# A change to a kernel

A Trainium2 kernel in raw Bass. Each change is traced through the code before it is run; then its result is given, and at the end why.

## The inputs

The reference program's inputs, by name, type and shape:

~~~text
x: float32 [2, 1024, 256]
ctx_1024: float32 [2, 154, 256]
fside_Bx16xSxS2_0: float32 [2, 16, 1024, 154]
mask_Bx16xSxS2_bk1: bool [2, 16, 1024, 154]
L0_attn_W_to: float32 [128, 256]
L0_attn_log_decay: float32 [64]
L0_attn_frequencies: float32 [64]
L0_attn_W_from: float32 [256, 128]
L0_attn_ln1_g: float32 [256]
L0_attn_ln1_b: float32 [256]
L0_attn_ln3_g: float32 [256]
L0_attn_ln3_b: float32 [256]
L0_attn_W_ffn1: float32 [1024, 256]
L0_attn_b_ffn1: float32 [1024]
L0_attn_W_ffn2: float32 [256, 1024]
L0_attn_b_ffn2: float32 [256]
L0_xattn_Wq: float32 [256, 256]
L0_xattn_bq: float32 [256]
L0_xattn_Wk: float32 [256, 256]
L0_xattn_bk: float32 [256]
L0_xattn_Wv: float32 [256, 256]
L0_xattn_bv: float32 [256]
L0_xattn_Wo: float32 [256, 256]
L0_xattn_bo: float32 [256]
L0_ffn_w1: float32 [1024, 256]
L0_ffn_conv_w: float32 [1024, 1, 3]
L0_ffn_conv_b: float32 [1024]
L0_ffn_w2: float32 [256, 1024]
L1_attn_Q: float32 [64, 256, 16]
L1_attn_K: float32 [64, 256, 16]
L1_attn_V: float32 [64, 256, 16]
L1_attn_W: float32 [256, 64, 16]
L1_xattn_q_weights: float32 [256, 16, 64]
L1_xattn_k_weights: float32 [256, 16, 64]
L1_xattn_v_weights: float32 [256, 16, 64]
L1_xattn_g_weights: float32 [256, 16, 64]
L1_xattn_g_bias: float32 [16, 64]
L1_xattn_o_weights: float32 [16, 64, 256]
L1_xattn_o_bias: float32 [256]
L1_ffn_w_gate: float32 [768, 256]
L1_ffn_w_up: float32 [768, 256]
L1_ffn_w_down: float32 [256, 768]
~~~

## The kernel

This version passes the check below. Parts that the changes do not touch are left out, as marked.

~~~python
from contextlib import ExitStack
import numpy as np
import concourse.bass as bass
from concourse import mybir
F32 = mybir.dt.float32
F32R = mybir.dt.float32r
BF16 = mybir.dt.bfloat16
U8 = mybir.dt.uint8
I16 = mybir.dt.int16
U16 = mybir.dt.uint16
ALU = mybir.AluOpType
ACT = mybir.ActivationFunctionType
AX = mybir.AxisListType
P = 128
B, S, D = 2, 1024, 256
# ... lines 16 to 43 left out
    def wait_ge(self, name, value):
        if value > self.met.get(name, 0):
            self.met[name] = value
            self.eng.wait_ge(self.sem(name), value)
# ... lines 48 to 155 left out
        bank, name, value = turn_room(k, L, T)
# ... lines 157 to 204 left out
        bank, half = turn_room(k, L, T)[0], net_half(L, T)
# ... lines 206 to 220 left out
        kind, srcs, dst, bank, by = k.flips[n]
# ... lines 222 to 259 left out
    kind, srcs, dst, bank, by = k.flips[n]
    bank = k.room.get(("flip", n), (bank,))[0]
    return k.PS[:, bank, :] if srcs[0].dtype == F32 else k.PS[:, bank, :].bitcast(BF16), srcs[0].shape[0], srcs[0].shape[1]
def flip_source(k, n):
    kind, srcs, dst, bank, by = k.flips[n]
# ... lines 265 to 545 left out
class Chain:
# ... lines 547 to 551 left out
    def offer(self, passed):
        close = 1 if passed >= 100 else 0
        while self.step and all(s in self.o.number for s in self.needs.get(self.step, ())):
            self.left -= passed
            passed = 0
# ... lines 557 to 570 left out
        for kind, wait in (*(beside if aside(L, t) else alone), ("put", 0)):
# ... lines 572 to 764 left out
        for kind, wait in (("sum", g["sum3"]), ("mean", 0), ("square", 0), ("root", 0), ("shift", g["shift3"]), ("side", 0)):
            yield wait, (kind, 3, T)
    else:
        for kind, wait in (("r", g["r3"]), ("stats", 0), ("aggr", 0), ("unit", 0)):
            yield wait, (kind, 3, T)
def near_tensor(e, w, k):
    sem, at, PS = k.sem, k.order.at, k.PS
# ... lines 772 to 862 left out
    sem, at, PS = k.sem, k.order.at, k.PS
# ... lines 864 to 901 left out
    sem, at, PS = k.sem, k.order.at, k.PS
# ... lines 903 to 1034 left out
    sem, at, PS = k.sem, k.order.at, k.PS
# ... lines 1036 to 1102 left out
    sem, at, PS = k.sem, k.order.at, k.PS
# ... lines 1104 to 1153 left out
    sem, at, a, PS = k.sem, k.order.at, k.a, k.PS
# ... lines 1155 to 1214 left out
    for n, (kind, srcs, dst, bank, by) in enumerate(k.flips):
# ... lines 1216 to 1229 left out
def causal_order(k):
# ... lines 1231 to 1237 left out
    rounds = causal_rounds()
    beside = [[] for _ in rounds]
# ... lines 1240 to 1254 left out
    for n in range(len(rounds)):
# ... lines 1256 to 1267 left out
    n = len(rounds) - 1
# ... lines 1269 to 1272 left out
    for step in o.steps:
# ... lines 1274 to 1289 left out
        for key, name, value in ends:
            if key in k.room:
                continue
# ... lines 1293 to 1296 left out
def tail_order(k):
# ... lines 1298 to 1320 left out
    rounds = len(chains) + 2
    for n in range(rounds):
        o.add(*[step for i, chain in enumerate(chains) if 0 <= n - i < 3 for step in chain[n - i]])
        for _ in range(len(extra) * (n + 1) // rounds - len(extra) * n // rounds):
            o.add(*extra[_ + len(extra) * n // rounds])
# ... lines 1326 to 1338 left out
class Rounds:
    def __init__(self):
        self.tiles = causal_rounds()
        self.before = [sum(len(x) for x in self.tiles[:n]) for n in range(len(self.tiles) + 1)]
    def places(self, n):
        start = 0
        for t, (u, qt) in enumerate(self.tiles[n]):
# ... lines 1346 to 1349 left out
    def passed(self, n, t, h):
        return 2 * self.before[n] + h * len(self.tiles[n]) + t + 1
    def slot(self, n, t=0):
        return n % 2 * 2 + t
def causal_column(n, t):
    tiles = causal_rounds()[n]
    return 1 - t if len(tiles) == 2 and tiles[0][0] == tiles[1][0] else t
# ... lines 1357 to 1359 left out
def causal_tensor(e, w, k):
    sem, at, PS, rounds = k.sem, k.order.at, k.PS, Rounds()
    def cq(u, blk):
        b, pair = u // HP, u % HP
        bank, name, value = k.room["cq", u, blk]
# ... lines 1365 to 1370 left out
        y.then_inc(sem("c.qmm"), 1)
    def ck(u, blk):
        b, pair = u // HP, u % HP
        bank, name, value = k.room["ck", u, blk]
        w.wait_ge(name, value)
        if u == 0:
            w.wait_ge("flip.scalar", k.first["ck"])
            w.wait_ge("ln.put", at("put", 4, 3 + 4 * blk))
        for c in range(DC):
            y = e.matmul(PS[:, bank, :], k.wqkv[1][:, c, pair * P:(pair + 1) * P], k.XT[:, c, b * S + blk * 512:b * S + (blk + 1) * 512], start=c == 0, stop=c == DC - 1)
        y.then_inc(sem("c.kmm"), 1)
    def cv(u, hf):
        b, pair = u // HP, u % HP
        bank, name, value = k.room["cv", u, hf]
        w.wait_ge(name, value)
        if u == 0:
            w.wait_ge("flip.scalar", k.first["cv"])
            w.wait_ge("ln.put", at("put", 4, 3 + 4 * hf))
        for q in range(4):
            t0 = b * S + (hf * 4 + q) * P
            for c in range(DC):
                y = e.matmul(PS[:, bank, q * P:(q + 1) * P], k.XT[:, c, t0:t0 + P], k.wqkv[2][:, c, pair * P:(pair + 1) * P], start=c == 0, stop=c == DC - 1)
        y.then_inc(sem("c.vmm"), 1)
    def cs(n):
        for t, u, qt, start in rounds.places(n):
            w.wait_ge("c.q", at("cq", u, qt // 4))
            w.wait_ge("c.k", at("ck", u, qt // 4))
            c0, c1 = start * P, (start + qt + 1) * P
            for lo in [c0] + ([512] if c0 < 512 < c1 else []):
                hi = min(c1, (lo // 512 + 1) * 512)
                for h in range(2):
                    if n:
                        w.wait_ge("c.exp", rounds.passed(n - 1, (len(rounds.tiles[n - 1]) - 1) * (lo // 512), h))
                    rows_ = slice(h * 64, (h + 1) * 64)
                    y = e.matmul(PS[:, 2 * h + lo // 512, lo % 512:lo % 512 + hi - lo], k.qT[u % 2][rows_, qt * P:(qt + 1) * P], k.kT[u % 2][rows_, lo - c0:hi - c0],
                                 start=True, stop=True, skip_group_check=True)
                    if hi == c1:
                        y.then_inc(sem("c.score"), 1)
    def ct(n):
        starts = [start for *_, start in rounds.places(n)]
        for i, group in enumerate(causal_groups(n)):
            bank, name, value = k.room["ct", n, i]
            w.wait_ge(name, value)
            for q, (h, t, j) in enumerate(group):
                w.wait_ge(("c.normal0", "c.normal1")[h], rounds.before[n] + t + 1)
                y = e.transpose(PS[:, bank, q * P:(q + 1) * P], k.px[n % 2][:, h, (starts[t] + j) * P:(starts[t] + j + 1) * P], k.ident[:, :])
            y.then_inc(sem("c.turn"), 1)
    def cp(n):
        for i in range(len(causal_groups(n))):
            by, m, _ = k.piece["ct", n, i]
            w.wait_ge("c.pT." + by, m)
        w.wait_ge("c.y", n)
        for t, u, qt, start in rounds.places(n):
            w.wait_ge("c.v", at("cv", u, qt // 4))
            c = causal_column(n, t) * P
            for j in range(qt + 1):
                for h in range(2):
                    y = e.matmul(PS[h * 64:(h + 1) * 64, 6, c:c + P], k.V[u % 2][:, j, h * 64:(h + 1) * 64], k.pT[n % 2][:, (1 - h) * BT + start + j, :],
                                 start=j == 0, stop=j == qt, skip_group_check=True)
        y.then_inc(sem("c.pv"), 1)
    def zout(T):
        t, bank = T % BT, T % 2
        w.wait_ge("c.y", ROUNDS * HP // 2 * (T // BT + 1))
        for by in ("scalar", "vector"):
            w.wait_ge("flip." + by, k.turned[by])
        if T < BT:
            bank, name, value = k.room["zout", T]
            w.wait_ge(name, value)
        elif t >= 2:
            w.wait_ge("ln.put", at("put", 5, T - 2))
        for p in range(HP):
            y = e.matmul(PS[:, bank, 0:D], k.YT[:, p, t * P:(t + 1) * P], k.WzT[:, p, :], start=p == 0, stop=p == HP - 1)
        y.then_inc(sem("c.zout"), 1)
    return {"cq": cq, "ck": ck, "cv": cv, "cs": cs, "ct": ct, "cp": cp, "zout": zout}
def causal_scalar(e, w, k):
    sem, at, PS, rounds = k.sem, k.order.at, k.PS, Rounds()
    def cq(u, blk):
        w.wait_ge("c.qmm", at("cq", u, blk))
        w.wait_ge("t2.conv", len(k.conv_pe))
        e.mul(k.qT[u % 2][:, blk * 512:(blk + 1) * 512], PS[:, k.room["cq", u, blk][0], :], -1.0 / 256).then_inc(sem("c.q"), 1)
# ... lines 1451 to 1463 stand in the diff
    def ct(n):
        for i in range(2):
            turned(n, i)
    def ctl(n):
        turned(n, 3)
    def turned(n, i):
        group, (_, _, m) = causal_groups(n)[i], k.piece["ct", n, i]
        w.wait_ge("c.turn", m)
        e.copy(k.pT[n % 2][:, 4 * i:4 * i + len(group), :].rearrange("p b q -> p (b q)"), PS[:, k.room["ct", n, i][0], 0:len(group) * P]).then_inc(sem("c.pT.scalar"), 1)
    def cy(n):
        tiles = rounds.tiles[n]
        (u, qt), (v, low) = tiles[0], tiles[-1]
        w.wait_ge("c.pv", n + 1)
        if len(tiles) == 1:
            e.copy(k.YT[:, u % HP, qt * P:(qt + 1) * P], PS[:, 6, 0:P]).then_inc(sem("c.y"), 1)
            return
        if u == v:
            dst = k.YT[:, u % HP, :].rearrange("p (t q) -> p t q", q=P)[:, low:qt + 1:qt - low, :]
        else:
            dst = k.YT[:, u % HP:v % HP + 1, qt * P:(qt + 1) * P]
        e.copy(dst, PS[:, 6, 0:2 * P].rearrange("p (t q) -> p t q", q=P)).then_inc(sem("c.y"), 1)
    return {"cq": cq, "cs": cs, "ce": ce, "ct": ct, "ctl": ctl, "cy": cy}
def causal_vector(e, w, k):
    sem, at, PS, rounds = k.sem, k.order.at, k.PS, Rounds()
    def wzp():
        w.wait_ge("load.wz", 16)
        for c in range(DC):
            e.tensor_copy(k.wzp[c].rearrange("p (h v) -> p h v", h=H), k.wz[:, c, :].rearrange("p (v h) -> p h v", h=H)).then_inc(sem("wzp"), 1)
    def ck(u, blk):
        w.wait_ge("c.kmm", at("ck", u, blk))
        w.wait_ge("t2.scale", 12)
        e.tensor_copy(k.kT[u % 2][:, blk * 512:(blk + 1) * 512], PS[:, k.room["ck", u, blk][0], :]).then_inc(sem("c.k"), 1)
    def cv(u, hf):
        w.wait_ge("c.vmm", at("cv", u, hf))
        w.wait_ge("t2.scale", 12)
        e.tensor_copy(k.V[u % 2][:, hf * 4:hf * 4 + 4, :].rearrange("p j v -> p (j v)"), PS[:, k.room["cv", u, hf][0], :]).then_inc(sem("c.v"), 1)
    earlier = {}
    def cs(n):
        w.wait_ge("zeroed", 4)
        w.wait_ge("c.exp", 2 * rounds.before[max(n - 1, 0)])
        for h in range(2):
            row = PS[:, 2 * h:2 * h + 2, :].rearrange("p b q -> p (b q)")
            for t, u, qt, start in rounds.places(n):
                slot, mid = rounds.slot(n, t), (start + qt) * P
                last, most = row[:, mid:mid + P], k.cm0[:, h, slot:slot + 1]
                w.wait_ge("c.score", rounds.scored(n, t if mid < 512 else len(rounds.tiles[n]) - 1, h))
                if qt:
                    earlier[n, t, h] = len(earlier) + 1
                    e.tensor_reduce(most, row[:, start * P:mid], AX.X, ALU.min).then_inc(sem("c.before"), 1)
                    w.wait_ge("c.before", earlier[n, t, h])
                e.tensor_tensor_reduce(last, last, k.cmask[:, :], 1.0, most if qt else -NEG, ALU.add, ALU.min, k.cnm[:, h, slot:slot + 1]).then_inc(sem("c.max"), 1)
    def ct(n):
        group, (_, _, m) = causal_groups(n)[2], k.piece["ct", n, 2]
        w.wait_ge("c.turn", m)
        e.tensor_copy(k.pT[n % 2][:, 8:8 + len(group), :].rearrange("p b q -> p (b q)"), PS[:, k.room["ct", n, 2][0], 0:len(group) * P]).then_inc(sem("c.pT.vector"), 1)
    def cn(n, h):
        many, slot = len(rounds.tiles[n]), rounds.slot(n)
        w.wait_ge("c.normal0", rounds.before[max(n - 1, 0)])
        w.wait_ge("c.exp", rounds.passed(n, many - 1, h))
        e.reciprocal(k.crl[:, h, slot:slot + many], k.cl[:, h, slot:slot + many]).then_inc(sem("c.rl"), 1)
        if h == 0:
            return
        w.wait_ge("c.rl", 2 * n + 2)
        for t, u, qt, start in rounds.places(n):
            x = k.px[n % 2][:, 1, start * P:(start + qt + 1) * P]
            e.tensor_scalar(x, x, k.crl[:, 1, slot + t:slot + t + 1], None, ALU.mult).then_inc(sem("c.normal1"), 1)
    def r(L, T):
        w.wait_ge("c.zout", at("zout", T))
        if T in OUTPUTS[LANES:]:
            w.wait_ge("ln.unit", at("unit", 5, OUTPUTS[OUTPUTS.index(T) - LANES]))
        e.scalar_tensor_tensor(k.r4[:, lane_of(5, T), :], PS[:, k.room["zout", T][0] if T < BT else T % 2, 0:D], 1.0 / 16, k.xt(T), ALU.mult, ALU.add).then_inc(sem("ln.r"), 1)
    return {"wzp": wzp, "ck": ck, "cv": cv, "cs": cs, "ct": ct, "cn": cn, "r5": r}
def causal_pool(e, w, k):
    sem, rounds = k.sem, Rounds()
    def setup():
        e.memset(k.cmask[:, :], 0.0).then_inc(sem("zeroed"), 1)
        w.wait_ge("zeroed", 3)
        e.affine_select(out=k.cmask[:, :], in_=k.cmask[:, :], compare_op=ALU.is_ge, fill=-NEG, base=0, pattern=[[-1, P]], channel_multiplier=1).then_inc(sem("zeroed"), 1)
    def cn(n, h):
        if h:
            return
        w.wait_ge("c.rl", 2 * n + 1)
        for t, u, qt, start in rounds.places(n):
            x, slot = k.px[n % 2][:, 0, start * P:(start + qt + 1) * P], rounds.slot(n, t)
# ... lines 1548 to 1636 left out
    sem, at, PS = k.sem, k.order.at, k.PS
# ... lines 1638 to 1661 left out
        bank, name, value = k.xroom["x.query", g, hf]
# ... lines 1663 to 1675 left out
        bank, name, value = k.xroom["x.turn", g, n]
# ... lines 1677 to 1683 left out
        bank, name, value = k.xroom["x.gate", g, hf]
# ... lines 1685 to 1715 left out
    sem, at, PS = k.sem, k.order.at, k.PS
# ... lines 1717 to 1734 left out
        bank = k.xroom["x.gate", g, hf][0]
# ... lines 1736 to 1744 left out
    sem, at, PS = k.sem, k.order.at, k.PS
    def value(b, p0):
        n, h0 = at("x.value", b, p0), p0 // 64
        bank = 6
# ... lines 1749 to 1887 left out
    sem, at, PS = k.sem, k.order.at, k.PS
# ... lines 1889 to 1978 left out
    sem, at, PS = k.sem, k.order.at, k.PS
# ... lines 1980 to 2003 left out
    sem, at, PS = k.sem, k.order.at, k.PS
# ... lines 2005 to 2074 left out
        k.PS = ctx.enter_context(nc.psum_tensor("PS", [P, 8, 512], F32))
        k.X = sb("X", [P, NT * D])
# ... lines 2077 to 2170 left out
~~~

## The check

Each version is built for the chip and then run in the instruction-level simulator with its race detector on. The run must end, and the outputs must be finite and agree with the reference within bounds. A version can fail by a data race, a semaphore race, a deadlock, NaN or inf, wrong values, a read of memory that it has not written, or a refusal by the build. The simulator fills memory that was never written with NaN and refuses most reads of bytes that still belong to an earlier tile.

## Change 1, to the kernel above

~~~diff
--- before.py
+++ after.py
@@ -1451,13 +1451,16 @@
     def cs(n):
         if n >= 2:
             w.wait_ge("c.turn", k.piece["ct", n - 2, len(causal_groups(n - 2)) - 1][2])
-        exps(n, 0)
+        exps(n, 0, (0,))
     def ce(n):
-        exps(n, 1)
-    def exps(n, h):
+        exps(n, 0, (1,))
+        exps(n, 1, (0, 1))
+    def exps(n, h, which):
         row = PS[:, 2 * h:2 * h + 2, :].rearrange("p b q -> p (b q)")
-        w.wait_ge("c.max", rounds.passed(n, len(rounds.tiles[n]) - 1, h))
         for t, u, qt, start in rounds.places(n):
+            if t not in which:
+                continue
+            w.wait_ge("c.max", rounds.passed(n, t, h))
             c0, c1, slot = start * P, (start + qt + 1) * P, rounds.slot(n, t)
             e.activation(k.px[n % 2][:, h, c0:c1], row[:, c0:c1], ACT.Exp, scale=-1.0, bias=k.cnm[:, h, slot:slot + 1],
                          accum_out=k.cl[:, h, slot:slot + 1]).then_inc(sem("c.exp"), 1)
~~~

### Trace

**Step 1, the hunk.** All of it is in `causal_scalar`.
- `cs(n)` now calls `exps(n, 0, (0,))`: head half 0, tile 0 only.
- `ce(n)` now runs `exps(n, 0, (1,))`, then `exps(n, 1, (0, 1))`.
- `exps` skips tiles outside `which`. Its wait moves inside the loop, from `c.max >= passed(n, last, h)` to `passed(n, t, h)`.
- Touched: PSUM banks 2h and 2h+1 (`row`), `k.px`, `k.cnm`, `k.cl`, and semaphores `c.max` and `c.exp`. No shape, tag or operand kind changes.

**Step 2, counts.** `passed` is `2 * self.before[n] + h * len(self.tiles[n]) + t + 1`. In a two-tile round with before = B the targets are 2B+1, 2B+2 (h=0), then 2B+3, 2B+4 (h=1). Vector `cs` loops h outside and t inside, so `c.max` rises in that order. The `c.exp` increments come in the order h0t0, h0t1, h1t0, h1t1, the same as before. In a one-tile round `exps(n, 0, (1,))` emits nothing and the count is still right. Each semaphore has one incrementing engine, so every target has one meaning.

**Step 3, operands of tile t.** Is `k.cnm[:, h, slot]` ready at the lower target? `tensor_tensor_reduce` writes it and carries the `c.max` increment for (h, t), so the value and the masked `last` block of that tile have landed. The `px` overwrite is still guarded by the `c.turn` wait in `cs(n)`, which comes first on this queue. By bytes, tile 0's exp is sound.

**Step 4, tensor writes after an earlier exp.** `cs` on the tensor engine waits `c.exp` for `(len - 1) * (lo // 512)`: tile 0's exp for the lower bank, the last tile's for the upper. The lower bank's guard means that the second tile never lies below column 512. The upper bank is released only by the last exp, which still comes after tile 0's on the in-order scalar queue. This holds.

**Step 5, who else is in the banks?** The old wait let the scalar engine into banks 2h and 2h+1 only once vector had finished every tile of that h. What is vector doing after `c.max` = 2B+1? Its next trip is t=1, same h: `tensor_reduce` over `row[:, start * P:mid]`, then `tensor_tensor_reduce(last, last, ...)`, which reads and writes `row[:, mid:mid + P]`. Before it vector waits only `c.score` and its own `c.before`; nothing there waits on `c.exp` of this round.

**Step 6, do the two tiles share a bank?** `causal_rounds` is left out, so its shape must be inferred. By step 4 tile 1 sits at columns 512 and up, so tile 0 has at least 4 blocks. A same-unit pair has qt > low, by `low:qt + 1:qt - low`; a cross-unit pair shares qt, so within 8 blocks it can only be 3+3. Query tiles 0, 1 and 2, where paired, therefore need partners with qt of at least 3, and only one partner per unit can be qt=3. The printed `t if mid < 512 else len(rounds.tiles[n]) - 1` also provides for a tile 0 that reaches the upper bank while another tile follows.

Take qt=6 with low=0, h=0. Tile 0 is columns 0 to 895, banks 0 and 1. Tile 1 is columns 896 to 1023, bank 1, with qt=0, so vector goes straight to the masked write. The scalar exp reads `row[:, 0:896]`, bank 1 included, over all 128 partitions. With h=1 the same meeting is possible in bank 3, since `ce` waits only 2B+3 before tile 0.

**Step 7, does this count when the bytes differ?** The Trainium skill's PSUM page says the hardware does not arbitrate: ScalarE and VectorE in one bank and 32-partition quadrant collide even at disjoint columns, reads included. All quadrants coincide here. The code's own `c.score` rule waits for the other tile's matmuls, which byte overlap would not require, so it guards by bank. Here no line closes the gap.

**Step 8, deadlock.** Vector `cn(n, 0)` waits for the last h0 exp, now issued in `ce(n)`. The round order is left out, so the place of `ce` relative to `cn` cannot be checked. That `ce` already fed `cn(n, 1)` makes a cycle unlikely, but does not exclude one.

**Step 9, weighing.** Counts, operands and score reuse hold. The certain gap is the missing order between tile 0's exp read and vector's mask write of tile 1 in the same upper bank; both become ready right after `c.max` reaches 2B+1. The expected first failure is a PSUM bank conflict reported as a data race. The remaining doubt is whether the detector works by bank and how the hidden rounds are packed.

Verdict before the run: it fails with a data race (chance of passing: 10 in 100).

### Result

The version failed with a data race.

~~~text
PsumBankConflict: PSUM bank conflict (core 0): Activation READ(PS) and the earlier DVE READ(PS) both use PSUM bank 1, partitions 0-31, and nothing orders them: the earlier instruction is DVE instruction #2671 and engine Activation is only synchronized with DVE instructions through #2670.
Prior Instruction I-18294 : DVE TensorReduce out=[dt.float32@cm0_set+1:[[8, 128], [1, 1]]] in=[dt.float32@PS_set+640:[[4096, 128], [1, 256]]] op=AluOpType.min axis=AxisListType.X  update:S[c_before]++1
Current Instruction I-11113 : ACT Activation wait:S[c_max]>=1 out=[dt.float32@px0_set:[[2048, 128], [1, 640]], dt.float32@cl_set:[[8, 128], [1, 1]]] in=[dt.float32@PS_set:[[4096, 128], [1, 640]], dt.float32@cnm_set:[[8, 128], [1, 1]], -1, 0] func=ActivationFunctionType.Exp  update:S[c_exp]++1
~~~

## Why change 1 failed

Another version passed the same check. Against the failing version:

~~~diff
--- before.py
+++ after.py
@@ -1460,7 +1460,7 @@
         for t, u, qt, start in rounds.places(n):
             if t not in which:
                 continue
-            w.wait_ge("c.max", rounds.passed(n, t, h))
+            w.wait_ge("c.max", rounds.passed(n, len(rounds.tiles[n]) - 1, h))
             c0, c1, slot = start * P, (start + qt + 1) * P, rounds.slot(n, t)
             e.activation(k.px[n % 2][:, h, c0:c1], row[:, c0:c1], ACT.Exp, scale=-1.0, bias=k.cnm[:, h, slot:slot + 1],
                          accum_out=k.cl[:, h, slot:slot + 1]).then_inc(sem("c.exp"), 1)
~~~

The changed line `w.wait_ge("c.max", rounds.passed(n, t, h))` releases tile 0's exp as soon as vector finishes tile 0. In the first round with t=0, h=0 the target is 2·0+0+0+1 = 1, the printed `S[c_max]>=1`.

The exp reads 640 columns from 0, so banks 0 and 1 (columns 512 to 639). Vector's next trip, t=1, issues `e.tensor_reduce(most, row[:, start * P:mid], AX.X, ALU.min)` over columns 640 to 895, also bank 1. It adds no wait: tile 0, with `mid` at 512, already waited for the same `c.score` target, and the message prints no wait on the reduce. Activation is ordered through DVE #2670, likely tile 0's `tensor_tensor_reduce`; the reduce is #2671. The bytes are disjoint.

The rule, in the message and the PSUM page of the Trainium skill, goes by bank and 32-partition quadrant, reads included.

The hunk's `rounds.passed(n, len(rounds.tiles[n]) - 1, h)` makes each exp wait for vector's last masked reduction of that h, after which vector moves to other banks. That is a cure; it is also the wait that protected the original kernel.

A chip could be harmed too: the skill reports ScalarE-read with VectorE-read at disjoint columns raising the collision error and mostly returning wrong data. This pair's actual overlap in time is not run.

The trace in hindsight. Step 5 decided it, naming the t=1 `tensor_reduce` that vector starts straight after `c.max` reaches 2B+1; steps 6 and 7 added the shared upper bank and the rule by bank. 

Step 6 rested on the left-out `causal_rounds`: its example, qt=6 with low=0, was a guess. The printed pair is 5 blocks (640 columns) followed by a tile whose reduce covers 256 columns from 640, so qt=4 and qt=2. Step 9 put the mask write first, while the message names the earlier `tensor_reduce` read of the same trip; both were unordered.

The message settles the doubt about detection by bank. The passing version keeps the split of `cs` and `ce`, with stricter waits, so step 8's deadlock doubt closes in the simulator.

To carry over. When a wait on PSUM work is lowered from a whole group to one tile, compare the banks of what the producer engine touches next with the banks the released read covers, not just the bytes.
